# A change to a kernel

A Trainium2 kernel in Tile. Each change is traced through the code before it is run; then its result is given, and at the end why.

## The inputs

From the reference program:

~~~python
kernel_name = 'mk_adj_resnorm_d2_adj_128_c4e846'
def setup_inputs(seed: int = 0):
    np.random.seed(seed)
    _w = jnp.asarray
    def _rec_inputs():
        import jax
        import jax.numpy as jnp
        _gk = jax.random.key(seed)
        x = -0.0003929 + 0.9999 * jax.random.normal(jax.random.fold_in(_gk, 1), (16, 1024, 128), jnp.float32)
        _a = jax.random.bernoulli(jax.random.fold_in(_gk, 2), 0.015625, (1024, 1024))
        _a = jnp.logical_or(_a, jnp.swapaxes(_a, -1, -2))
        _a = jnp.logical_or(_a, jnp.eye(1024, dtype=bool))
        _af = _a.astype(jnp.float32)
        _af = _af * jax.random.uniform(jax.random.fold_in(_gk, 3), (1024, 1024), jnp.float32, 0.05, 0.00012207)
        adj = _af
        return x, adj
    x, adj = _rec_inputs()
    def _L0_gnn_setup():
        import jax, jax.numpy as jnp
        import numpy as np
        key = jax.random.key(seed)
        k1, k2, k3, k4 = jax.random.split(key, 4)
        B, N, F_in, F_out = (16, 8192, 128, 128)
        x = jax.random.normal(k1, (B, N, F_in), dtype=jnp.float32)
        adj = jax.random.uniform(k2, (N, N), dtype=jnp.float32) / N
        stdv = 1.0 / np.sqrt(F_in)
        weight = jax.random.uniform(k3, (F_in, F_out), dtype=jnp.float32, minval=-stdv, maxval=stdv)
        bias = jax.random.uniform(k4, (F_out,), dtype=jnp.float32, minval=-stdv, maxval=stdv)
        return {'x': x, 'adj': adj, 'weight': weight, 'bias': bias}
    _L0_gnn_all = _L0_gnn_setup()
    _L0_gnn_in = {k: v for k, v in _L0_gnn_all.items() if k in ('weight', 'bias', )}
    del _L0_gnn_all
    def _L1_gnn_setup():
        import jax, jax.numpy as jnp
        import numpy as np
        B, N, D = (32, 1024, 128)
        TIME_STEP = 5
        key = jax.random.key(seed)
        ks = jax.random.split(key, 12)
        s2 = 1.0 / np.sqrt(2 * D)
        s1 = 1.0 / np.sqrt(D)
        return {'input': jax.random.normal(ks[0], (B, N, D), jnp.float32), 'in_matrix': jax.random.uniform(ks[1], (N, N), jnp.float32), 'out_matrix': jax.random.uniform(ks[2], (N, N), jnp.float32), 'w3_w': jax.random.normal(ks[3], (D, 2 * D), jnp.float32) * s2, 'w3_b': jnp.zeros((D,), jnp.float32), 'u3_w': jax.random.normal(ks[4], (D, D), jnp.float32) * s1, 'u3_b': jnp.zeros((D,), jnp.float32), 'w4_w': jax.random.normal(ks[5], (D, 2 * D), jnp.float32) * s2, 'w4_b': jnp.zeros((D,), jnp.float32), 'w5_w': jax.random.normal(ks[6], (D, 2 * D), jnp.float32) * s2, 'w5_b': jnp.zeros((D,), jnp.float32), 'u5_w': jax.random.normal(ks[7], (D, D), jnp.float32) * s1, 'u5_b': jnp.zeros((D,), jnp.float32), 'time_step': TIME_STEP}
    _L1_gnn_all = _L1_gnn_setup()
    _L1_gnn_in = {k: v for k, v in _L1_gnn_all.items() if k in ('w3_w', 'w3_b', 'u3_w', 'u3_b', 'w4_w', 'w4_b', 'w5_w', 'w5_b', 'u5_w', 'u5_b', )}
    del _L1_gnn_all
    return {
        "x": x,
        "adj": adj,
        "L0_gnn_weight": _L0_gnn_in["weight"],
        "L0_gnn_bias": _L0_gnn_in["bias"],
        "L1_gnn_w3_w": _L1_gnn_in["w3_w"],
        "L1_gnn_w3_b": _L1_gnn_in["w3_b"],
        "L1_gnn_u3_w": _L1_gnn_in["u3_w"],
        "L1_gnn_u3_b": _L1_gnn_in["u3_b"],
        "L1_gnn_w4_w": _L1_gnn_in["w4_w"],
        "L1_gnn_w4_b": _L1_gnn_in["w4_b"],
        "L1_gnn_w5_w": _L1_gnn_in["w5_w"],
        "L1_gnn_w5_b": _L1_gnn_in["w5_b"],
        "L1_gnn_u5_w": _L1_gnn_in["u5_w"],
        "L1_gnn_u5_b": _L1_gnn_in["u5_b"],
    }
~~~

## The kernel

This version passes the check below.

~~~python
from contextlib import ExitStack
import concourse.bass as bass
import concourse.tile as tile
from concourse import mybir
from concourse.bass import ts
from concourse.masks import make_identity
from concourse._compat import with_exitstack
F32 = mybir.dt.float32
AF = mybir.ActivationFunctionType
ALU = mybir.AluOpType
EPS = 1e-5
STEPS = 5
GROUP = 4
@with_exitstack
def kernel_body(
    ctx: ExitStack,
    tc: tile.TileContext,
    x: bass.AP,
    adj: bass.AP,
    w0: bass.AP,
    b0: bass.AP,
    w3_w: bass.AP,
    w3_b: bass.AP,
    u3_w: bass.AP,
    u3_b: bass.AP,
    w4_w: bass.AP,
    w4_b: bass.AP,
    w5_w: bass.AP,
    w5_b: bass.AP,
    u5_w: bass.AP,
    u5_b: bass.AP,
    out: bass.AP,
):
    nc = tc.nc
    B, N, D = x.shape
    P = 128
    assert D == P and N % P == 0 and B % GROUP == 0
    C = N // P
    HALF = 512
    NH = N // HALF
    CH = HALF // P
    const = ctx.enter_context(tc.tile_pool(name="const", bufs=1))
    ld = ctx.enter_context(tc.tile_pool(name="ld", bufs=3))
    state = ctx.enter_context(tc.tile_pool(name="state", bufs=GROUP + 2))
    work = ctx.enter_context(tc.tile_pool(name="work", bufs=2))
    ps_m = ctx.enter_context(tc.tile_pool(name="ps_m", bufs=2, space=bass.MemoryType.PSUM))
    ps_g = ctx.enter_context(tc.tile_pool(name="ps_g", bufs=4, space=bass.MemoryType.PSUM))
    ps_t = ctx.enter_context(tc.tile_pool(name="ps_t", bufs=2, space=bass.MemoryType.PSUM))
    x_in = {}
    def load_x(b):
        x_in[b] = ld.tile([P, C, D], F32, tag="x", name=f"x_{b}")
        nc.sync.dma_start(x_in[b], x[b].rearrange("(p c) d -> p c d", c=C))
    ident = const.tile([P, P], F32, name="ident")
    make_identity(nc, ident)
    adj_t = const.tile([P, C, N], F32, name="adj_t")
    adj_rows = adj.rearrange("(p c) m -> c p m", c=C)
    for c in range(C):
        raw = ld.tile([P, N], F32, tag="adj", name=f"adj_{c}")
        (nc.sync if c % 2 == 0 else nc.scalar).dma_start(raw, adj_rows[c])
        cols = raw.rearrange("p (q k) -> p k q", k=C)
        for h in range(NH):
            pt = ps_t.tile([P, CH, P], F32, tag="t", name=f"pt_adj_{c}_{h}")
            for k in range(CH):
                nc.tensor.transpose(pt[:, k, :], cols[:, h * CH + k, :], ident)
            dst = adj_t[:, ts(h, CH), ts(c, P)]
            if h % 2 == 0:
                nc.vector.tensor_copy(dst, pt)
            else:
                nc.scalar.copy(dst, pt)
        if c == C // 2:
            load_x(0)
    load_x(1)
    w0_sb = const.tile([P, D], F32, name="w0_sb")
    nc.sync.dma_start(w0_sb, w0)
    b0_bc = const.tile([P, D], F32, name="b0_bc")
    nc.sync.dma_start(b0_bc, bass.AP(tensor=b0.tensor, offset=b0.offset, ap=[[0, P], [1, D]]))
    bias = const.tile([P, 8], F32, name="bias")
    for j, v in enumerate((w3_b, w4_b, w5_b, u3_b, u5_b)):
        nc.scalar.dma_start(bias[:, j : j + 1], v[:, None])
    bz = const.tile([P, 1], F32, name="bz")
    br = const.tile([P, 1], F32, name="br")
    bh = const.tile([P, 1], F32, name="bh")
    nc.vector.tensor_add(bz, bias[:, 0:1], bias[:, 3:4])
    nc.vector.tensor_add(br, bias[:, 1:2], bias[:, 3:4])
    nc.vector.tensor_add(bh, bias[:, 2:3], bias[:, 4:5])
    def gate_weight(w, name):
        cat = w.shape[1] == 2 * D
        rows = work.tile([P, w.shape[1]], F32, tag=f"w{w.shape[1]}", name=f"{name}_rows")
        nc.scalar.dma_start(rows, w)
        if cat:
            both = work.tile([P, D], F32, tag="wsum", name=f"{name}_sum")
            nc.vector.tensor_add(both, rows[:, :D], rows[:, D:])
            rows = both
        pt = ps_t.tile([P, CH, P], F32, tag="t", name=f"pt_{name}")
        nc.tensor.transpose(pt[:, 0, :], rows, ident)
        w_t = const.tile([P, D], F32, name=f"{name}_t")
        nc.vector.tensor_copy(w_t, pt[:, 0, :])
        return w_t
    w3_t = gate_weight(w3_w, "w3")
    w4_t = gate_weight(w4_w, "w4")
    w5_t = gate_weight(w5_w, "w5")
    u3_t = gate_weight(u3_w, "u3")
    u5_t = gate_weight(u5_w, "u5")
    power = const.tile([P, C], F32, name="power")
    nc.vector.memset(power, -0.5)
    rows, res, h_t = {}, {}, {}
    m_t, z_t, rh_t = {}, {}, {}
    def layernorm(y, dst, tag):
        stats = work.tile([P, C, 6], F32, tag="stats", name=f"stats_{tag}")
        mv = work.tile([P, C, 2], F32, tag="mv", name=f"mv_{tag}")
        for c in range(C):
            nc.vector.bn_stats(stats[:, c, :], y[:, c, :])
            nc.vector.bn_aggr(mv[:, c, :], stats[:, c, :])
        rstd = work.tile([P, C], F32, tag="rstd", name=f"rstd_{tag}")
        nc.vector.tensor_scalar(rstd, mv[:, :, 1], EPS, None, ALU.add)
        nc.gpsimd.tensor_tensor(rstd, rstd, power, ALU.pow)
        for c in range(C):
            nc.vector.tensor_scalar(
                dst[:, c, :], y[:, c, :], mv[:, c, 0:1], rstd[:, c : c + 1],
                ALU.subtract, ALU.mult,
            )
    def aggregate(b, s, h):
        src = x_in[b] if s < 0 else rows[b]
        if h == 0:
            m_t[b] = work.tile([P, N], F32, tag="m", name=f"m_{b}_{s}")
        pm = ps_m.tile([P, HALF], F32, tag="m", name=f"pm_{b}_{s}_{h}")
        for c in range(C):
            nc.tensor.matmul(
                pm, src[:, c, :], adj_t[:, c, ts(h, HALF)], start=(c == 0), stop=(c == C - 1)
            )
        nc.scalar.copy(m_t[b][:, ts(h, HALF)], pm)
    def layer0(b):
        xb = x_in.pop(b)
        for c in range(C):
            nc.gpsimd.tensor_add(xb[:, c, :], xb[:, c, :], b0_bc)
        y = work.tile([P, C, D], F32, tag="y", name=f"y0_{b}")
        for h in range(NH):
            pg = ps_g.tile([P, HALF], F32, tag="g", name=f"po_{b}_{h}")
            pg3 = pg.rearrange("p (k d) -> p k d", k=CH)
            for k in range(CH):
                nc.tensor.matmul(
                    pg3[:, k, :], m_t[b][:, ts(h * CH + k, P)], w0_sb, start=True, stop=True
                )
            nc.vector.tensor_add(y[:, ts(h, CH), :], pg3, xb[:, ts(h, CH), :])
        res[b] = state.tile([P, C, D], F32, tag="res", name=f"res_{b}")
        layernorm(y, res[b], f"0_{b}")
        rows[b] = res[b]
    def layer0_transpose(b):
        h_t[b] = state.tile([P, N], F32, tag="h", name=f"h_{b}_in")
        for h in range(NH):
            pt = ps_t.tile([P, CH, P], F32, tag="t", name=f"pt0_{b}_{h}")
            for k in range(CH):
                nc.tensor.transpose(pt[:, k, :], rows[b][:, h * CH + k, :], ident)
            nc.scalar.copy(h_t[b][:, ts(h, HALF)], pt.rearrange("p k q -> p (k q)"))
    def gates(b, s):
        z_t[b] = work.tile([P, N], F32, tag="z", name=f"z_{b}_{s}")
        rh_t[b] = work.tile([P, N], F32, tag="rh", name=f"rh_{b}_{s}")
        u3 = work.tile([P, N], F32, tag="u3", name=f"u3_{b}_{s}")
        for h in range(NH):
            cols = ts(h, HALF)
            pu = ps_g.tile([P, HALF], F32, tag="g", name=f"pu_{b}_{s}_{h}")
            nc.tensor.matmul(pu, u3_t, h_t[b][:, cols], start=True, stop=True)
            nc.scalar.copy(u3[:, cols], pu)
        for w_t, b_t, dst in ((w4_t, br, rh_t[b]), (w3_t, bz, z_t[b])):
            for h in range(NH):
                cols = ts(h, HALF)
                pg = ps_g.tile([P, HALF], F32, tag="g", name=f"pg_{b}_{s}_{h}")
                nc.tensor.matmul(pg, w_t, m_t[b][:, cols], start=True, stop=True)
                nc.vector.tensor_add(dst[:, cols], pg, u3[:, cols])
                nc.scalar.activation(dst[:, cols], dst[:, cols], AF.Sigmoid, bias=b_t)
                if w_t is w4_t:
                    nc.vector.tensor_mul(dst[:, cols], dst[:, cols], h_t[b][:, cols])
    def update(b, s):
        old = h_t[b]
        h_t[b] = state.tile([P, N], F32, tag="h", name=f"h_{b}_{s}")
        hv = work.tile([P, N], F32, tag="hv", name=f"hv_{b}_{s}")
        for h in range(NH):
            cols = ts(h, HALF)
            pg = ps_g.tile([P, HALF], F32, tag="g", name=f"ph_{b}_{s}_{h}")
            nc.tensor.matmul(pg, w5_t, m_t[b][:, cols], start=True, stop=False)
            nc.tensor.matmul(pg, u5_t, rh_t[b][:, cols], start=False, stop=True)
            nc.scalar.activation(hv[:, cols], pg, AF.Tanh, bias=bh)
            nc.vector.tensor_sub(hv[:, cols], hv[:, cols], old[:, cols])
            nc.vector.tensor_mul(hv[:, cols], hv[:, cols], z_t[b][:, cols])
            nc.vector.tensor_add(h_t[b][:, cols], old[:, cols], hv[:, cols])
    def back_to_rows(b, s):
        last = s == STEPS - 1
        if last:
            dst = work.tile([P, C, D], F32, tag="y", name=f"y1_{b}")
        else:
            dst = rows[b] = state.tile([P, C, D], F32, tag="rows", name=f"rows_{b}_{s}")
        for h in range(NH):
            pt = ps_t.tile([P, CH, P], F32, tag="t", name=f"pt_{b}_{s}_{h}")
            for k in range(CH):
                nc.tensor.transpose(pt[:, k, :], h_t[b][:, ts(h * CH + k, P)], ident)
            if last:
                nc.vector.tensor_add(dst[:, ts(h, CH), :], pt, res[b][:, ts(h, CH), :])
            else:
                nc.scalar.copy(dst[:, ts(h, CH), :], pt)
        if last:
            o = work.tile([P, C, D], F32, tag="o", name=f"o_{b}")
            layernorm(dst, o, f"1_{b}")
            nc.gpsimd.dma_start(out[b].rearrange("(p c) d -> p c d", c=C), o)
    units = [
        (g * GROUP + j, s)
        for g in range(B // GROUP)
        for s in range(-1, STEPS)
        for j in range(GROUP)
    ]
    prev = None
    for unit in [*units, None]:
        if unit is not None:
            b, s = unit
            if s < 0 and b + 2 < B:
                load_x(b + 2)
            aggregate(b, s, 0)
        if prev is not None and prev[1] >= 0:
            update(*prev)
        if unit is not None:
            for h in range(1, NH):
                aggregate(b, s, h)
            if s < 0:
                layer0(b)
            else:
                gates(b, s)
        if prev is not None:
            if prev[1] < 0:
                layer0_transpose(prev[0])
            else:
                back_to_rows(*prev)
        prev = unit
_INS = [
    "x", "adj", "L0_gnn_weight", "L0_gnn_bias",
    "L1_gnn_w3_w", "L1_gnn_w3_b", "L1_gnn_u3_w", "L1_gnn_u3_b", "L1_gnn_w4_w", "L1_gnn_w4_b",
    "L1_gnn_w5_w", "L1_gnn_w5_b", "L1_gnn_u5_w", "L1_gnn_u5_b",
]
_OUTS = [((16, 1024, 128), "float32")]
def kernel(**inputs):
    import numpy as _np
    import concourse.bacc as _bacc
    import concourse.tile as _tile
    from concourse import mybir as _mybir
    from concourse.bass_utils import run_bass_kernel_spmd as _run
    nc = _bacc.Bacc("TRN2", target_bir_lowering=False, num_devices=1)
    arrays, args = {}, []
    for name in _INS:
        a = _np.ascontiguousarray(inputs[name])
        arrays[f"in_{name}_dram"] = a
        args.append(nc.dram_tensor(f"in_{name}_dram", a.shape, _mybir.dt.from_np(a.dtype), kind="ExternalInput").ap())
    for i, (shape, dtype) in enumerate(_OUTS):
        dt = _mybir.dt.from_np(_np.dtype(dtype))
        args.append(nc.dram_tensor(f"out_{i}_dram", shape, dt, kind="ExternalOutput").ap())
    with _tile.TileContext(nc) as tc:
        kernel_body(tc, *args)
    r = _run(nc, [arrays], core_ids=[0])
    got = tuple(r.results[0][f"out_{i}_dram"] for i in range(len(_OUTS)))
    return got[0]
~~~

## The check

Each version is built for the chip and then run in the instruction-level simulator with its race detector on. The run must end, and the outputs must be finite and agree with the reference within bounds. A version can fail by a data race, a semaphore race, a deadlock, NaN or inf, wrong values, a read of memory that it has not written, or a refusal by the build. The simulator fills memory that was never written with NaN and refuses most reads of bytes that still belong to an earlier tile. Tile gives a tile its slot at its first write; tiles of one tag take their slots in the order in which the code first writes them, while other ready work may be reordered; a deadlock over slots is found when the kernel is built. The race detector takes semaphore waits and drains, with what follows from them, as order. Queue order serves between TensorE's matmuls and transposes, except in the row-tile case below; on another engine it does not order a compute instruction's write after an earlier compute instruction's read, whatever the distance. It also counts as data races, when nothing orders them, two engines on one PSUM bank and 32-partition quadrant, reads included; two matmuls from different row tiles of one tiling mode into one bank and quadrant; and two Pool instructions in which different Q7 cores both read or both write the same 16 partitions, the cores being counted from each operand's start partition. A wait on an engine's compute instruction covers its earlier compute instructions. Most reads of SBUF or PSUM bytes last written under another tensor's name are refused, padding included.

## Change 1, to the kernel above

~~~diff
--- before.py
+++ after.py
@@ -10,7 +10,7 @@
 ALU = mybir.AluOpType
 EPS = 1e-5
 STEPS = 5
-GROUP = 4
+QUAD = 4
 @with_exitstack
 def kernel_body(
     ctx: ExitStack,
@@ -34,201 +34,360 @@
     nc = tc.nc
     B, N, D = x.shape
     P = 128
-    assert D == P and N % P == 0 and B % GROUP == 0
     C = N // P
-    HALF = 512
-    NH = N // HALF
-    CH = HALF // P
+    HALF = N // 2
+    QT = N // 4
+    CH = C // 2
+    assert D == P and N == 1024 and B % QUAD == 0
+    NQ = B // QUAD
+    PSUM = bass.MemoryType.PSUM
     const = ctx.enter_context(tc.tile_pool(name="const", bufs=1))
-    ld = ctx.enter_context(tc.tile_pool(name="ld", bufs=3))
-    state = ctx.enter_context(tc.tile_pool(name="state", bufs=GROUP + 2))
-    work = ctx.enter_context(tc.tile_pool(name="work", bufs=2))
-    ps_m = ctx.enter_context(tc.tile_pool(name="ps_m", bufs=2, space=bass.MemoryType.PSUM))
-    ps_g = ctx.enter_context(tc.tile_pool(name="ps_g", bufs=4, space=bass.MemoryType.PSUM))
-    ps_t = ctx.enter_context(tc.tile_pool(name="ps_t", bufs=2, space=bass.MemoryType.PSUM))
-    x_in = {}
-    def load_x(b):
-        x_in[b] = ld.tile([P, C, D], F32, tag="x", name=f"x_{b}")
-        nc.sync.dma_start(x_in[b], x[b].rearrange("(p c) d -> p c d", c=C))
+    work = ctx.enter_context(tc.tile_pool(name="work", bufs=1))
+    dram = ctx.enter_context(tc.tile_pool(name="dram", bufs=1, space=bass.MemoryType.DRAM))
+    ps_m = ctx.enter_context(tc.tile_pool(name="ps_m", bufs=1, space=PSUM))
+    ps_g = ctx.enter_context(tc.tile_pool(name="ps_g", bufs=3, space=PSUM))
+    rows = const.tile([P, QUAD, C, D], F32, name="rows")
+    hid = const.tile([P, QUAD, N], F32, name="hid")
+    agg = const.tile([P, QUAD, N], F32, name="agg")
+    tsum = const.tile([P, 4, 2, CH, D], F32, name="tsum")
+    first = const.tile([P, 2, N], F32, name="first")
+    inner = [const.tile([P, 4, 2, 2, D], F32, name=f"inner{i}") for i in range(2)]
+    ypad = [const.tile([P, C, D], F32, name=f"ypad{i}") for i in range(2)]
+    z_of = [tsum[:, i].rearrange("p k c d -> p (k c d)") for i in range(2)]
+    rh_of = [tsum[:, 2 + i].rearrange("p k c d -> p (k c d)") for i in range(2)]
+    saved = dram.tile([B, P, N], F32, name="saved")
+    seeded = [ps_m.tile([P, HALF], F32, name=f"seeded{i}") for i in range(2)]
+    def bank(name):
+        return ps_g.tile([P, HALF], F32, tag="g", name=name)
+    def as_rows(b, src):
+        return src[b].rearrange("(p c) d -> p c d", c=C)
     ident = const.tile([P, P], F32, name="ident")
     make_identity(nc, ident)
-    adj_t = const.tile([P, C, N], F32, name="adj_t")
+    blk = [[const.tile([P, CH, HALF], F32, name=f"a{i}{j}") for j in range(2)] for i in range(2)]
+    s1 = const.tile([P, CH, HALF], F32, name="s1")
+    s2 = const.tile([P, CH, HALF], F32, name="s2")
+    s4 = const.tile([P, CH, HALF], F32, name="s4")
+    outer = {1: blk[0][0], 2: blk[0][1], 3: s4, 4: blk[1][1], 5: s1, 6: s2, 7: blk[1][0]}
+    extra = {
+        n: const.tile([P, 4 if n < 3 else 3, 2, QT], F32, name=f"e{n}") for n in outer
+    }
+    def quarter(n, i, j):
+        return outer[n][:, 2 * j : 2 * j + 2, ts(i, QT)]
+    left = {}
+    for n in outer:
+        e = extra[n]
+        left[n] = {
+            1: quarter(n, 0, 0), 2: quarter(n, 0, 1), 3: e[:, 2], 4: quarter(n, 1, 1),
+            5: e[:, 0], 6: e[:, 1], 7: e[:, 3] if n < 3 else quarter(n, 1, 0),
+        }
+    def inner_left(n, eng):
+        lt = left[n]
+        eng.tensor_add(lt[5], quarter(n, 1, 0), lt[4])
+        eng.tensor_sub(lt[6], lt[5], lt[1])
+        eng.tensor_sub(lt[3], lt[2], lt[6])
+        eng.tensor_sub(lt[7], lt[1], quarter(n, 1, 0))
+    def load(q, dst, src_of):
+        for k in range(QUAD):
+            nc.sync.dma_start(dst[:, k], src_of(q * QUAD + k))
+    def x_rows(b):
+        return as_rows(b, x)
+    def saved_rows(b):
+        return saved[b].rearrange("p (c d) -> p c d", c=C)
     adj_rows = adj.rearrange("(p c) m -> c p m", c=C)
     for c in range(C):
-        raw = ld.tile([P, N], F32, tag="adj", name=f"adj_{c}")
+        raw = agg[:, c % QUAD]
         (nc.sync if c % 2 == 0 else nc.scalar).dma_start(raw, adj_rows[c])
         cols = raw.rearrange("p (q k) -> p k q", k=C)
-        for h in range(NH):
-            pt = ps_t.tile([P, CH, P], F32, tag="t", name=f"pt_adj_{c}_{h}")
+        i, at = divmod(c, CH)
+        for j in range(2):
+            pt = bank(f"pt_adj_{c}_{j}")
+            pt3 = pt.rearrange("p (k q) -> p k q", k=CH)
             for k in range(CH):
-                nc.tensor.transpose(pt[:, k, :], cols[:, h * CH + k, :], ident)
-            dst = adj_t[:, ts(h, CH), ts(c, P)]
-            if h % 2 == 0:
-                nc.vector.tensor_copy(dst, pt)
+                nc.tensor.transpose(pt3[:, k, :], cols[:, j * CH + k, :], ident)
+            dst = blk[i][j][:, :, ts(at, P)]
+            if j == 0:
+                nc.vector.tensor_copy(dst, pt3)
             else:
-                nc.scalar.copy(dst, pt)
-        if c == C // 2:
-            load_x(0)
-    load_x(1)
+                nc.scalar.copy(dst, pt3)
+        if c == CH - 1:
+            load(0, rows, x_rows)
+            inner_left(1, nc.vector)
+            inner_left(2, nc.gpsimd)
+    def outer_left():
+        nc.vector.tensor_add(s1, blk[1][0], blk[1][1])
+        nc.vector.tensor_sub(s2, s1, blk[0][0])
+        nc.vector.tensor_sub(s4, blk[0][1], s2)
+        nc.gpsimd.tensor_sub(blk[1][0], blk[0][0], blk[1][0])
+        inner_left(3, nc.vector)
+        inner_left(6, nc.vector)
+        inner_left(7, nc.gpsimd)
+        inner_left(5, nc.vector)
+        inner_left(4, nc.gpsimd)
     w0_sb = const.tile([P, D], F32, name="w0_sb")
-    nc.sync.dma_start(w0_sb, w0)
+    nc.scalar.dma_start(w0_sb, w0)
     b0_bc = const.tile([P, D], F32, name="b0_bc")
-    nc.sync.dma_start(b0_bc, bass.AP(tensor=b0.tensor, offset=b0.offset, ap=[[0, P], [1, D]]))
+    nc.scalar.dma_start(b0_bc, bass.AP(tensor=b0.tensor, offset=b0.offset, ap=[[0, P], [1, D]]))
     bias = const.tile([P, 8], F32, name="bias")
-    for j, v in enumerate((w3_b, w4_b, w5_b, u3_b, u5_b)):
-        nc.scalar.dma_start(bias[:, j : j + 1], v[:, None])
     bz = const.tile([P, 1], F32, name="bz")
     br = const.tile([P, 1], F32, name="br")
     bh = const.tile([P, 1], F32, name="bh")
-    nc.vector.tensor_add(bz, bias[:, 0:1], bias[:, 3:4])
-    nc.vector.tensor_add(br, bias[:, 1:2], bias[:, 3:4])
-    nc.vector.tensor_add(bh, bias[:, 2:3], bias[:, 4:5])
-    def gate_weight(w, name):
-        cat = w.shape[1] == 2 * D
-        rows = work.tile([P, w.shape[1]], F32, tag=f"w{w.shape[1]}", name=f"{name}_rows")
-        nc.scalar.dma_start(rows, w)
-        if cat:
-            both = work.tile([P, D], F32, tag="wsum", name=f"{name}_sum")
-            nc.vector.tensor_add(both, rows[:, :D], rows[:, D:])
-            rows = both
-        pt = ps_t.tile([P, CH, P], F32, tag="t", name=f"pt_{name}")
-        nc.tensor.transpose(pt[:, 0, :], rows, ident)
-        w_t = const.tile([P, D], F32, name=f"{name}_t")
-        nc.vector.tensor_copy(w_t, pt[:, 0, :])
-        return w_t
-    w3_t = gate_weight(w3_w, "w3")
-    w4_t = gate_weight(w4_w, "w4")
-    w5_t = gate_weight(w5_w, "w5")
-    u3_t = gate_weight(u3_w, "u3")
-    u5_t = gate_weight(u5_w, "u5")
     power = const.tile([P, C], F32, name="power")
     nc.vector.memset(power, -0.5)
-    rows, res, h_t = {}, {}, {}
-    m_t, z_t, rh_t = {}, {}, {}
-    def layernorm(y, dst, tag):
-        stats = work.tile([P, C, 6], F32, tag="stats", name=f"stats_{tag}")
-        mv = work.tile([P, C, 2], F32, tag="mv", name=f"mv_{tag}")
+    w_t = {n: const.tile([P, D], F32, name=f"{n}_t") for n in ("w3", "w4", "w5", "u3", "u5")}
+    def weights():
+        for j, v in enumerate((w3_b, w4_b, w5_b, u3_b, u5_b)):
+            nc.scalar.dma_start(bias[:, j : j + 1], v[:, None])
+        nc.vector.tensor_add(bz, bias[:, 0:1], bias[:, 3:4])
+        nc.vector.tensor_add(br, bias[:, 1:2], bias[:, 3:4])
+        nc.vector.tensor_add(bh, bias[:, 2:3], bias[:, 4:5])
+        for n, (name, w) in enumerate(
+            (("w3", w3_w), ("w4", w4_w), ("w5", w5_w), ("u3", u3_w), ("u5", u5_w))
+        ):
+            raw = ypad[n % 2].rearrange("p c d -> p (c d)")
+            nc.scalar.dma_start(raw[:, : w.shape[1]], w)
+            if w.shape[1] == 2 * D:
+                nc.vector.tensor_add(raw[:, :D], raw[:, :D], raw[:, D : 2 * D])
+            pt = bank(f"pt_{name}")
+            nc.tensor.transpose(pt[:, :P], raw[:, :D], ident)
+            nc.vector.tensor_copy(w_t[name], pt[:, :P])
+        for t in seeded:
+            nc.tensor.matmul(t, w_t["w3"], hid[:, 0, :HALF], start=True, stop=True)
+    def layernorm(y, tag):
+        stats = work.tile([P, C, 6], F32, tag="stats", bufs=2, name=f"stats_{tag}")
+        mv = work.tile([P, C, 2], F32, tag="mv", bufs=2, name=f"mv_{tag}")
         for c in range(C):
             nc.vector.bn_stats(stats[:, c, :], y[:, c, :])
             nc.vector.bn_aggr(mv[:, c, :], stats[:, c, :])
-        rstd = work.tile([P, C], F32, tag="rstd", name=f"rstd_{tag}")
+        rstd = work.tile([P, C], F32, tag="rstd", bufs=2, name=f"rstd_{tag}")
         nc.vector.tensor_scalar(rstd, mv[:, :, 1], EPS, None, ALU.add)
         nc.gpsimd.tensor_tensor(rstd, rstd, power, ALU.pow)
+        shift = work.tile([P, C], F32, tag="shift", bufs=2, name=f"shift_{tag}")
+        nc.vector.scalar_tensor_tensor(shift, mv[:, :, 0], -1.0, rstd, ALU.mult, ALU.mult)
         for c in range(C):
-            nc.vector.tensor_scalar(
-                dst[:, c, :], y[:, c, :], mv[:, c, 0:1], rstd[:, c : c + 1],
-                ALU.subtract, ALU.mult,
+            nc.scalar.activation(
+                y[:, c, :], y[:, c, :], AF.Identity,
+                bias=shift[:, c : c + 1], scale=rstd[:, c : c + 1],
             )
-    def aggregate(b, s, h):
-        src = x_in[b] if s < 0 else rows[b]
-        if h == 0:
-            m_t[b] = work.tile([P, N], F32, tag="m", name=f"m_{b}_{s}")
-        pm = ps_m.tile([P, HALF], F32, tag="m", name=f"pm_{b}_{s}_{h}")
+    def inner_sums(xs, dst, eng):
+        eng.tensor_sub(dst[0], xs(0, 1), xs(0, 0))
+        eng.tensor_sub(dst[1], xs(1, 1), dst[0])
+        eng.tensor_sub(dst[2], xs(1, 1), xs(0, 1))
+        eng.tensor_sub(dst[3], xs(1, 0), dst[1])
+    def blocks_of(src, ns):
+        halves = src.rearrange("p b (h j c) d -> p b h j c d", h=2, j=2)
+        if ns == (1, 2):
+            return lambda j, k: halves[:, k, :, j]
+        if ns == (3,):
+            return lambda j, k: halves[:, 2 + k, 1:2, j]
+        at = {(6, 7): slice(1, 3), (5, 4): slice(0, 4, 3)}[ns]
+        return lambda j, k: tsum[:, at, k, 2 * j : 2 * j + 2]
+    def sums_of(src, ns, eng):
+        t = inner[0 if ns in ((1, 2), (6, 7)) else 1]
+        inner_sums(blocks_of(src, ns), [t[:, i, : len(ns)] for i in range(4)], eng)
+    def outer_sums(src):
+        lo, hi = src[:, 0:2], src[:, 2:4]
+        nc.vector.tensor_sub(tsum[:, 0], hi[:, :, :CH], lo[:, :, :CH])
+        nc.vector.tensor_sub(tsum[:, 1], hi[:, :, CH:], tsum[:, 0])
+        nc.vector.tensor_sub(tsum[:, 2], hi[:, :, CH:], hi[:, :, :CH])
+        nc.vector.tensor_sub(tsum[:, 3], lo[:, :, CH:], tsum[:, 1])
+    def chain(tag, src, ns, results, hooks):
+        xs = blocks_of(src, ns)
+        t = inner[0 if ns in ((1, 2), (6, 7)) else 1]
+        w = len(ns) * QT
+        right = {
+            1: xs(0, 0), 2: xs(1, 0), 3: xs(1, 1), 4: t[:, 3], 5: t[:, 0], 6: t[:, 1], 7: t[:, 2],
+        }
+        def product(a, pm, start):
+            for o, n in enumerate(ns):
+                for c in range(2):
+                    nc.tensor.matmul(
+                        pm[:, ts(o, QT)], right[a][:, o, c, :], left[n][a][:, c, :],
+                        start=(start and o == 0 and c == 0), stop=(c == 1),
+                        skip_group_check=True,
+                    )
+            for hook in hooks.get(a, ()):
+                hook()
+        def acc(name):
+            return ps_m.tile([P, HALF], F32, tag=name, name=f"p{name}_{tag}")
+        def part(name):
+            return work.tile([P, HALF], F32, tag=name, bufs=1, name=f"{name}_{tag}")
+        def flat(t):
+            return t[:, :w].rearrange("p (o q) -> p o q", o=len(ns))
+        pa = acc("a")
+        product(1, pa, True)
+        p1 = part("p1")
+        nc.scalar.copy(p1[:, :w], pa[:, :w])
+        pb = acc("b")
+        product(6, pb, True)
+        u2 = part("u2")
+        nc.vector.tensor_add(u2[:, :w], pb[:, :w], p1[:, :w])
+        product(2, pa, False)
+        nc.scalar.copy(results(0, 0), flat(pa))
+        product(7, pb, False)
+        u3 = part("u3")
+        nc.vector.tensor_add(u3[:, :w], pb[:, :w], p1[:, :w])
+        pc = acc("c")
+        product(5, pc, True)
+        nc.vector.tensor_add(results(1, 1), flat(pc), flat(u3))
+        product(4, pb, False)
+        nc.vector.tensor_add(results(1, 0), flat(pb), flat(p1))
+        product(3, pc, False)
+        nc.vector.tensor_add(results(0, 1), flat(pc), flat(u2))
+    def aggregate(tag, src, hooks):
+        c11, c21 = agg[:, 0:2, :HALF], agg[:, 0:2, HALF:]
+        c12, c22 = agg[:, 2:4, :HALF], agg[:, 2:4, HALF:]
+        room = src.rearrange("p b c d -> p b (c d)")
+        def two(t):
+            return t.rearrange("p (k n) -> p k n", k=2)
+        def into(t):
+            v = t.rearrange("p o (k i n) -> p o k i n", k=2, i=2)
+            return lambda i, k: v[:, :, k, i]
+        chain(f"12_{tag}", src, (1, 2), into(first), hooks)
+        sums_of(src, (6, 7), nc.vector)
+        nc.vector.tensor_add(c11, two(first[:, 0]), two(first[:, 1]))
+        chain(
+            f"3_{tag}", src, (3,), lambda i, k: agg[:, 2 + k : 3 + k, ts(i, QT)],
+            hooks.get("late", {}),
+        )
+        sums_of(src, (5, 4), nc.gpsimd)
+        p6, p7, p5, p4 = (room[:, k] for k in range(4))
+        chain(f"67_{tag}", src, (6, 7), into(room[:, 0:2]), {})
+        nc.vector.tensor_add(p6, p6, first[:, 0])
+        nc.vector.tensor_add(p7, p7, p6)
+        nc.vector.tensor_add(c12, c12, two(p6))
+        chain(f"54_{tag}", src, (5, 4), into(room[:, 2:4]), {})
+        nc.vector.tensor_add(c21, two(p7), two(p4))
+        nc.vector.tensor_add(c22, two(p7), two(p5))
+        nc.vector.tensor_add(c12, c12, two(p5))
+    def project(q, k, room):
+        b = q * QUAD + k
+        y = room[:, k]
+        nc.sync.dma_start(y, x_rows(b))
+        for h in range(2):
+            po = bank(f"po_{b}_{h}")
+            po3 = po.rearrange("p (k d) -> p k d", k=CH)
+            for c in range(CH):
+                nc.tensor.matmul(
+                    po3[:, c, :], agg[:, k, ts(h * CH + c, P)], w0_sb, start=True, stop=True
+                )
+            nc.vector.tensor_add(y[:, ts(h, CH), :], po3, y[:, ts(h, CH), :])
         for c in range(C):
+            nc.gpsimd.tensor_add(y[:, c, :], y[:, c, :], b0_bc)
+        layernorm(y, f"0_{b}")
+        nc.sync.dma_start(saved_rows(b), y)
+    hid_rows = hid.rearrange("p b (c d) -> p b c d", c=C)
+    rooms = [rows, hid_rows]
+    outer_left()
+    for q in range(NQ):
+        room = rooms[q % 2]
+        if q > 0:
+            load(q, room, x_rows)
+        sums_of(room, (1, 2), nc.vector)
+        sums_of(room, (3,), nc.gpsimd)
+        outer_sums(room)
+        hooks = {}
+        if q > 0:
+            def projection(k, q=q):
+                return lambda: project(q - 1, k, rooms[(q - 1) % 2])
+            hooks = {6: [projection(0)], 2: [projection(1)], 7: [projection(2)], 5: [projection(3)]}
+        aggregate(f"x{q}", room, hooks)
+    weights()
+    for k in range(QUAD):
+        project(NQ - 1, k, rooms[(NQ - 1) % 2])
+    def gates(tag, k):
+        z, rh = z_of[k % 2], rh_of[k % 2]
+        for h in range(2):
+            cols = ts(h, HALF)
+            pu = bank(f"pu_{tag}_{k}_{h}")
+            pz = seeded[h]
             nc.tensor.matmul(
-                pm, src[:, c, :], adj_t[:, c, ts(h, HALF)], start=(c == 0), stop=(c == C - 1)
+                pu, w_t["u3"], hid[:, k, cols], start=True, stop=True, skip_group_check=True
             )
-        nc.scalar.copy(m_t[b][:, ts(h, HALF)], pm)
-    def layer0(b):
-        xb = x_in.pop(b)
-        for c in range(C):
-            nc.gpsimd.tensor_add(xb[:, c, :], xb[:, c, :], b0_bc)
-        y = work.tile([P, C, D], F32, tag="y", name=f"y0_{b}")
-        for h in range(NH):
-            pg = ps_g.tile([P, HALF], F32, tag="g", name=f"po_{b}_{h}")
-            pg3 = pg.rearrange("p (k d) -> p k d", k=CH)
-            for k in range(CH):
-                nc.tensor.matmul(
-                    pg3[:, k, :], m_t[b][:, ts(h * CH + k, P)], w0_sb, start=True, stop=True
-                )
-            nc.vector.tensor_add(y[:, ts(h, CH), :], pg3, xb[:, ts(h, CH), :])
-        res[b] = state.tile([P, C, D], F32, tag="res", name=f"res_{b}")
-        layernorm(y, res[b], f"0_{b}")
-        rows[b] = res[b]
-    def layer0_transpose(b):
-        h_t[b] = state.tile([P, N], F32, tag="h", name=f"h_{b}_in")
-        for h in range(NH):
-            pt = ps_t.tile([P, CH, P], F32, tag="t", name=f"pt0_{b}_{h}")
-            for k in range(CH):
-                nc.tensor.transpose(pt[:, k, :], rows[b][:, h * CH + k, :], ident)
-            nc.scalar.copy(h_t[b][:, ts(h, HALF)], pt.rearrange("p k q -> p (k q)"))
-    def gates(b, s):
-        z_t[b] = work.tile([P, N], F32, tag="z", name=f"z_{b}_{s}")
-        rh_t[b] = work.tile([P, N], F32, tag="rh", name=f"rh_{b}_{s}")
-        u3 = work.tile([P, N], F32, tag="u3", name=f"u3_{b}_{s}")
-        for h in range(NH):
+            nc.scalar.copy(pz, pu)
+            nc.tensor.matmul(
+                pu, w_t["w4"], agg[:, k, cols], start=False, stop=True, skip_group_check=True
+            )
+            nc.scalar.activation(rh[:, cols], pu, AF.Sigmoid, bias=br)
+            nc.vector.tensor_mul(rh[:, cols], rh[:, cols], hid[:, k, cols])
+            nc.tensor.matmul(
+                pz, w_t["w3"], agg[:, k, cols], start=False, stop=True, skip_group_check=True
+            )
+            nc.scalar.activation(z[:, cols], pz, AF.Sigmoid, bias=bz)
+    def update(tag, k):
+        z, rh = z_of[k % 2], rh_of[k % 2]
+        for h in range(2):
             cols = ts(h, HALF)
-            pu = ps_g.tile([P, HALF], F32, tag="g", name=f"pu_{b}_{s}_{h}")
-            nc.tensor.matmul(pu, u3_t, h_t[b][:, cols], start=True, stop=True)
-            nc.scalar.copy(u3[:, cols], pu)
-        for w_t, b_t, dst in ((w4_t, br, rh_t[b]), (w3_t, bz, z_t[b])):
-            for h in range(NH):
-                cols = ts(h, HALF)
-                pg = ps_g.tile([P, HALF], F32, tag="g", name=f"pg_{b}_{s}_{h}")
-                nc.tensor.matmul(pg, w_t, m_t[b][:, cols], start=True, stop=True)
-                nc.vector.tensor_add(dst[:, cols], pg, u3[:, cols])
-                nc.scalar.activation(dst[:, cols], dst[:, cols], AF.Sigmoid, bias=b_t)
-                if w_t is w4_t:
-                    nc.vector.tensor_mul(dst[:, cols], dst[:, cols], h_t[b][:, cols])
-    def update(b, s):
-        old = h_t[b]
-        h_t[b] = state.tile([P, N], F32, tag="h", name=f"h_{b}_{s}")
-        hv = work.tile([P, N], F32, tag="hv", name=f"hv_{b}_{s}")
-        for h in range(NH):
-            cols = ts(h, HALF)
-            pg = ps_g.tile([P, HALF], F32, tag="g", name=f"ph_{b}_{s}_{h}")
-            nc.tensor.matmul(pg, w5_t, m_t[b][:, cols], start=True, stop=False)
-            nc.tensor.matmul(pg, u5_t, rh_t[b][:, cols], start=False, stop=True)
-            nc.scalar.activation(hv[:, cols], pg, AF.Tanh, bias=bh)
-            nc.vector.tensor_sub(hv[:, cols], hv[:, cols], old[:, cols])
-            nc.vector.tensor_mul(hv[:, cols], hv[:, cols], z_t[b][:, cols])
-            nc.vector.tensor_add(h_t[b][:, cols], old[:, cols], hv[:, cols])
-    def back_to_rows(b, s):
-        last = s == STEPS - 1
-        if last:
-            dst = work.tile([P, C, D], F32, tag="y", name=f"y1_{b}")
-        else:
-            dst = rows[b] = state.tile([P, C, D], F32, tag="rows", name=f"rows_{b}_{s}")
-        for h in range(NH):
-            pt = ps_t.tile([P, CH, P], F32, tag="t", name=f"pt_{b}_{s}_{h}")
-            for k in range(CH):
-                nc.tensor.transpose(pt[:, k, :], h_t[b][:, ts(h * CH + k, P)], ident)
-            if last:
-                nc.vector.tensor_add(dst[:, ts(h, CH), :], pt, res[b][:, ts(h, CH), :])
+            ph = bank(f"ph_{tag}_{k}_{h}")
+            nc.tensor.matmul(ph, w_t["w5"], agg[:, k, cols], start=True, stop=False)
+            nc.tensor.matmul(ph, w_t["u5"], rh[:, cols], start=False, stop=True)
+            hv = first[:, 1, cols]
+            nc.scalar.activation(hv, ph, AF.Tanh, bias=bh)
+            nc.vector.tensor_sub(hv, hv, hid[:, k, cols])
+            nc.vector.tensor_mul(hv, hv, z[:, cols])
+            nc.vector.tensor_add(hid[:, k, cols], hid[:, k, cols], hv)
+    def turn(name, src):
+        pt = bank(name)
+        pt3 = pt.rearrange("p (k q) -> p k q", k=CH)
+        for c in range(CH):
+            nc.tensor.transpose(pt3[:, c, :], src(c), ident)
+        return pt3
+    def back_to_rows(tag, k):
+        for h in range(2):
+            pt = turn(f"pt_{tag}_{k}_{h}", lambda c: hid[:, k, ts(h * CH + c, P)])
+            nc.scalar.copy(rows[:, k, ts(h, CH), :], pt)
+    def to_hidden(q, k):
+        for h in range(2):
+            pt = turn(f"pt0_{q}_{k}_{h}", lambda c: rows[:, k, h * CH + c, :])
+            nc.scalar.copy(hid[:, k, ts(h, HALF)], pt.rearrange("p k q -> p (k q)"))
+    def finish(q, k):
+        b = q * QUAD + k
+        y = ypad[k % 2]
+        nc.sync.dma_start(y, saved_rows(b))
+        for h in range(2):
+            pt = turn(f"pt1_{b}_{h}", lambda c: hid[:, k, ts(h * CH + c, P)])
+            nc.vector.tensor_add(y[:, ts(h, CH), :], pt, y[:, ts(h, CH), :])
+        layernorm(y, f"1_{b}")
+        nc.sync.dma_start(as_rows(b, out), y)
+    def hidden_of(q, k):
+        return lambda: to_hidden(q, k)
+    for q in range(NQ):
+        for s in range(STEPS):
+            tag = f"{q}_{s}"
+            hooks = {}
+            if s == 0:
+                load(q, rows, saved_rows)
+                sums_of(rows, (1, 2), nc.vector)
+                sums_of(rows, (3,), nc.gpsimd)
+                outer_sums(rows)
+                if q > 0:
+                    hooks = {6: [lambda: finish(q - 1, 2)], 5: [lambda: finish(q - 1, 3)]}
+                hooks["late"] = {
+                    a: [hidden_of(q, k)] for a, k in ((1, 0), (2, 1), (5, 2), (3, 3))
+                }
             else:
-                nc.scalar.copy(dst[:, ts(h, CH), :], pt)
-        if last:
-            o = work.tile([P, C, D], F32, tag="o", name=f"o_{b}")
-            layernorm(dst, o, f"1_{b}")
-            nc.gpsimd.dma_start(out[b].rearrange("(p c) d -> p c d", c=C), o)
-    units = [
-        (g * GROUP + j, s)
-        for g in range(B // GROUP)
-        for s in range(-1, STEPS)
-        for j in range(GROUP)
-    ]
-    prev = None
-    for unit in [*units, None]:
-        if unit is not None:
-            b, s = unit
-            if s < 0 and b + 2 < B:
-                load_x(b + 2)
-            aggregate(b, s, 0)
-        if prev is not None and prev[1] >= 0:
-            update(*prev)
-        if unit is not None:
-            for h in range(1, NH):
-                aggregate(b, s, h)
-            if s < 0:
-                layer0(b)
-            else:
-                gates(b, s)
-        if prev is not None:
-            if prev[1] < 0:
-                layer0_transpose(prev[0])
-            else:
-                back_to_rows(*prev)
-        prev = unit
+                def rest(tag=tag):
+                    back_to_rows(tag, 3)
+                    sums_of(rows, (3,), nc.gpsimd)
+                    outer_sums(rows)
+                hooks = {6: [lambda: back_to_rows(tag, 2)], 5: [rest]}
+            aggregate(tag, rows, hooks)
+            last = s == STEPS - 1
+            back = finish if last else back_to_rows
+            at = q if last else f"{q}_{s + 1}"
+            gates(tag, 0)
+            gates(tag, 1)
+            update(tag, 0)
+            gates(tag, 2)
+            update(tag, 1)
+            back(at, 0)
+            gates(tag, 3)
+            update(tag, 2)
+            back(at, 1)
+            if not last:
+                sums_of(rows, (1, 2), nc.gpsimd)
+            update(tag, 3)
+    for k in (2, 3):
+        finish(NQ - 1, k)
 _INS = [
     "x", "adj", "L0_gnn_weight", "L0_gnn_bias",
     "L1_gnn_w3_w", "L1_gnn_w3_b", "L1_gnn_u3_w", "L1_gnn_u3_b", "L1_gnn_w4_w", "L1_gnn_w4_b",
~~~

### Trace

**Step 1. The diff in order.**
- `GROUP` becomes `QUAD`; `QT = 256`, `HALF = 512`, `CH = 4`, `NQ = 4`.
- Pools: `ld`, `state` and `ps_t` go; `work` has bufs=1, `dram` is new, `ps_m` has bufs=1, `ps_g` has bufs=3.
- New const tiles: `rows`, `hid`, `agg`, `tsum`, `first`, `inner0/1`, `ypad0/1`, `blk`, `s1`, `s2`, `s4`, seven `extra`; also DRAM `saved` and PSUM `seeded0/1`.
- `adj` is transposed into four blocks, and two levels of seven-product block multiplication replace the dense aggregate.
- `weights()` moves after the first phase and seeds two PSUM banks.
- `layernorm` works in place with an ACT Identity; `project` stores to `saved`.
- `gates`, `update`, `finish` and the hook order are rewritten.

**Step 2. PSUM banks.** `ps_m` holds `seeded0`, `seeded1` and tags `a`, `b`, `c`, each one bank: 5. `ps_g` tag `g` takes 3. The total is 8 of 8, an exact fit. Unnamed tags go by name: the old `gate_weight` kept five live `w_t` tiles in a bufs=1 pool under different names.

**Step 3. The outer algebra.** Are the products the right ones? `s1 = A21+A22`, `s2 = s1-A11`, `s4 = A12-s2`, and `blk[1][0]` becomes `A11-A21` after `s1` has read it. The sums are T1 = B12-B11, T2 = B22-T1, T3 = B22-B12 and T4 = B21-T2. Then C11 = P1+P2, U2 = P6+P1, U3 = U2+P7, C12 = U2+P5+P3, C21 = U3+P4 and C22 = U3+P5. `aggregate` forms exactly these; `slice(1, 3)` picks T2,T3 for (6,7) and `slice(0, 4, 3)` picks T1,T4 for (5,4).

**Step 4. The inner chain in PSUM.** `product(1, pa, True)` starts only at o=0, c=0, which clears the whole bank's bits. At o=1, c=0, columns 256..511 have clear bits and are overwritten, then c=1 adds. `product(2, pa, False)` meets set bits and gives P1+P2. `pb` runs through P6, P6+P7, P6+P7+P4, with `p1` added outside; `pc` runs through P5, P5+P3. All four results are right. For `ns=(3,)` only 256 columns are written and only `[:, :w]` is read.

**Step 5. In-place left operands.** For n>=3, `left[n][7]` is `quarter(n,1,0)`, overwritten last in `inner_left`, after `lt[5]` read it. `s4` is built from `s2` before `inner_left(6)`. For n<3, `e[:, 3]` exists. At c=3, `blk[0][0]` and `blk[0][1]` have all four column pieces, so `inner_left(1)` and `(2)` read written data.

**Step 6. Is the room overwritten too early?** Chains 12 and 3 read `src`. `into(room[:, 0:2])` follows both, and chains 67 and 54 read only `tsum` and `inner`. At q=1 the projection hooks 6,2,7,5 all run inside chain 12, before `c11` writes `agg`. They use the other room. At s=0 the late hooks 1,2,5,3 read `rows` within chain 3, before chain 67 writes it. In a middle step, hook 6 writes rows of batch 2 and hook 5 those of batch 3; chain 12 reads only batches 0 and 1. For the last q, `finish` of batches 2 and 3 follows the loop.

**Step 7. `z` and `rh` live in `tsum`.** The order is gates 0, gates 1, update 0, gates 2, update 1, gates 3, update 2, update 3. Parity slots are read before reuse. `outer_sums` comes later, in `rest` or at the next s=0. `hv = first[:, 1, cols]` reuses P2, consumed by `c11`.

**Step 8. ACT seed in PSUM.** `nc.scalar.copy(pz, pu)` is followed by a matmul with start=False. The Trainium skill, page PSUM, says engine writes do not change the bits, and the matmul adds where they are set. `weights()` writes all 512 columns of both seeded banks with start=True, reading `hid[:, 0, :HALF]`, which holds finite q=3 results. No later start=True touches those banks, so the seed is kept. `pu` keeps its bits between its two matmuls and its reads are dependencies on the same tile.

**Step 9. Layernorm and operands.** `shift = -mean*rstd` and Identity with scale and bias gives (y-mean)*rstd. GpSimd operands (`inner`, `blk`, `rstd`, y) are all SBUF. Every VectorE add takes one PSUM input. `saved` is written by `project` and read by `load` under the same tile name.

**Step 10. Slot cycles.** Tags `a`, `b`, `c`, `p1`, `u2`, `u3` are fully read before the next chain's writes in code order. Hooks use only `g`, whose tiles are each consumed at once. No cycle shows.

**Step 11. SBUF bytes per partition.** Little is recycled, so the sum is formed.
- `rows`, `hid`, `agg`, `tsum`: 4 x 16384 = 65536.
- `first` 8192, `inner` 16384, `ypad` 8192: running 98304.
- `ident` 512, `blk` 32768, `s1/s2/s4` 24576: 156160.
- `extra`: 2 x 8192 + 5 x 6144 = 47104: 203264.
- `w0_sb`, `b0_bc` 1024; five `w_t` 2560: 206848.
- `bias`, `bz`, `br`, `bh`, `power`, padded to 32 each: 160: 207008.
- `work` `p1`, `u2`, `u3`: 6144: 213152.
- `stats` 2x192, `mv` 2x64, `rstd` 2x32, `shift` 2x32: 640: 213792.

The Trainium skill, page SBUF, gives 224 KiB active less 16 KiB of descriptor scratch: 229376 - 16384 = 212992. The total is 800 bytes over. Could something share? The tags are distinct, both pools stay open in `ctx` to the end, and the seven `extra` tiles carry seven names. Even without padding the small tiles save only 84 bytes. Dropping the GpSimd DMA does not release the scratch in any printed line: `Bacc("TRN2", ...)` passes no size for it.

**Step 12. Weighing.** The arithmetic, the PSUM bits and the lifetimes all close. The riskiest data access, the seeded accumulate, closes on `for t in seeded:` in `weights()`. The one open fault is the SBUF total, 213792 against about 208 KiB, which would be met at allocation, before any run. The figure "about 208 KiB" leaves some doubt, since the margin is under 1 KiB. The forecast is a build refusal for lack of space, with a pass as the alternative if the true limit is slightly larger.

Verdict before the run: the build refuses it (chance of passing: 36 in 100).

### Result

The version was refused by the build.

~~~text
ValueError: Not enough space for pool "work" with 6.625 kb per partition, max_allocated=0 in MemoryType.SB. There was 5.6875 kb per partition left
  Pool allocated at kernel.py:45
  line 413, in kernel: kernel_body(tc, *args)
~~~

## Trying a fix

Step 11 found it. Pool "work" needs 6.625 kb, its 6144 + 640 bytes, and 5.6875 kb remain after `const`: 960 bytes short. `u3` (2048 bytes) is an avoidable tile, since its sum can wait in `results(1, 1)`, which is free by then.

~~~diff
--- before.py
+++ after.py
@@ -225,9 +225,8 @@
         nc.scalar.copy(results(0, 0), flat(pa))
         product(7, pb, False)
-        u3 = part("u3")
-        nc.vector.tensor_add(u3[:, :w], pb[:, :w], p1[:, :w])
+        nc.vector.tensor_add(results(1, 1), flat(pb), flat(p1))
         pc = acc("c")
         product(5, pc, True)
-        nc.vector.tensor_add(results(1, 1), flat(pc), flat(u3))
+        nc.vector.tensor_add(results(1, 1), flat(pc), results(1, 1))
         product(4, pb, False)
         nc.vector.tensor_add(results(1, 0), flat(pb), flat(p1))
~~~

Pool `work` falls to 4736 bytes against 5824 left, 1088 spare. The new risk is the earlier write: `product(5, ...)` runs a hook between the two adds, but no hook touches `first`, and chains 3, 67 and 54 neither read their destinations nor run a hook on them. The sums keep their operands and order. What remains is a fault the refused build hid, such as a race or the seeded accumulate; the PSUM bits and lifetimes appear to close. Chance of passing: 80 in 100.

The patched version passed the check.

The run confirms the cause and cures it for the check: the pool fits and no second fault shows; the patched version was not run on a chip. `results(1, 1)` takes over the role of `u3` with the same sums in the same order. Nothing of the change's algebra is given up. `p1` and `u2` could likewise wait in `results(1, 0)` and `results(0, 1)`.

## Why change 1 failed

The rule comes from the message: a pool must fit in what is left per partition, and all its tags stay reserved together while it is open. The Trainium skill, page SBUF, gives roughly 208 KiB usable, which agrees closely. Before the change, the large per-batch arrays shared tags in `ld`, `state` and `work`, and that sum fitted. The change keeps most of its arrays in `const`, each under its own name, so no two of them share a slot.

On a chip. The build refuses this version, so no program exists and nothing reaches a chip.

The trace in hindsight. Step 11 decided it, and its 6784 bytes for `work` (6144 + 640) match the message exactly. Its "800 bytes over" is false: the message gives 6784 - 5824 = 960. The listed `const` tiles do sum to 207008, which under 212992 would leave 5984, so 160 bytes are not accounted for by the trace's sum.

Step 9's "Every VectorE add takes one PSUM input" is false: the `c11` add takes none. Step 10's "Hooks use only `g`" is false: the projection hooks run `layernorm`, which takes `stats`, `mv`, `rstd` and `shift`.

The refusal settles step 12's doubt about the true limit.

To carry over. When a change keeps many uniquely named tiles in pools open to the end, sum every pool in bytes, times its buffers, against the usable SBUF. A total within 1 KiB of the limit needs allowance for bytes that the printed tiles do not show.
